# A change to a kernel

A Trainium2 kernel in raw Bass. Each change is traced through the code before it is run; then its result is given, and at the end why.

## The inputs

From the reference program:

~~~python
kernel_name = 'mk_dlrm_tower_d1_rec_r8_7775a5'
~~~

The reference program's inputs, by name, type and shape:

~~~text
r_dense_features: float32 [512, 128]
ids: int32 [512, 26]
tbl_0: float32 [125000, 128]
tbl_1: float32 [12500, 128]
tbl_2: float32 [12500, 128]
tbl_3: float32 [12500, 128]
tbl_4: float32 [1250, 128]
tbl_5: float32 [1250, 128]
tbl_6: float32 [1250, 128]
tbl_7: float32 [1250, 128]
tbl_8: float32 [1000, 128]
tbl_9: float32 [12500, 128]
tbl_10: float32 [1000, 128]
tbl_11: float32 [1000, 128]
tbl_12: float32 [1000, 128]
tbl_13: float32 [1250, 128]
tbl_14: float32 [12500, 128]
tbl_15: float32 [1250, 128]
tbl_16: float32 [1000, 128]
tbl_17: float32 [1250, 128]
tbl_18: float32 [1250, 128]
tbl_19: float32 [12500, 128]
tbl_20: float32 [12500, 128]
tbl_21: float32 [12500, 128]
tbl_22: float32 [1000, 128]
tbl_23: float32 [1000, 128]
tbl_24: float32 [1000, 128]
tbl_25: float32 [1000, 128]
W_top1: float32 [607, 512]
b_top1: float32 [512]
W_top2: float32 [512, 256]
b_top2: float32 [256]
W_top3: float32 [256, 1]
~~~

## The kernel

This version passes the check below.

~~~python
import concourse.bass as bass
from concourse import mybir
from contextlib import ExitStack
BATCH = 512
DIM = 128
TABLES = 26
FEATS = TABLES + 1
ROWS = 128
TILES = BATCH // ROWS
HID1, HID2 = 512, 256
PAIRS = FEATS * (FEATS - 1) // 2
PICKED = [8, 10, 11, 12, 16]
PICKS = len(PICKED)
PICK_VOCAB = 1000
PICK_CHUNKS = 8
PICK_PARTS = PICK_VOCAB // PICK_CHUNKS
PIECES = 2
GATHERED = [i for i in range(TABLES) if i not in PICKED]
FIXED = 1 + PICKS
SLOTS = [0] + [i + 1 for i in PICKED] + [i + 1 for i in GATHERED]
RING = 4
GROUP_SIZES = [4, 4, 4, 3, 2, 2, 1, 1]
GROUPS = [range(sum(GROUP_SIZES[:g]), sum(GROUP_SIZES[:g + 1])) for g in range(len(GROUP_SIZES))]
PAIR_ROWS = FEATS - 1
BUNCH = 16
BUNCHES = ROWS // BUNCH
USES = len(GROUPS) + BUNCHES
assert sum(GROUP_SIZES) == len(GATHERED) and USES % RING == 0 and len(GROUPS) % RING == 0
GROUPS_AFTER_PICK = [(), (0,), (1, 2), (3,), (4, 5, 6, 7)]
QUADS, QUAD = 4, 32
CHUNKS = -(-PAIR_ROWS // QUADS)
H1_TILES = HID1 // 128
H2_TILES = HID2 // 128
def dlrm_tower(nc, dense, ids, ids_picked, tables, w_dense, w_pairs, b1, w2, b2, w3, out):
    fp32 = mybir.dt.float32
    fp32r = mybir.dt.float32r
    i32 = mybir.dt.int32
    ALU = mybir.AluOpType
    ACT = mybir.ActivationFunctionType
    ctx = ExitStack()
    with ctx:
        def sb(name, shape, dt=fp32):
            return ctx.enter_context(nc.sbuf_tensor(name, shape, dt))
        def bank(name):
            return ctx.enter_context(nc.psum_tensor(name, [128, 512], fp32))
        def sem(name):
            return ctx.enter_context(nc.semaphore(name))
        idx = sb("idx", [ROWS, TILES, TABLES], i32)
        emb = sb("emb", [ROWS, len(GATHERED), DIM])
        dense_sb = sb("dense_sb", [ROWS, TILES, DIM])
        fixedT = sb("fixedT", [DIM, FIXED, BATCH])
        embT = sb("embT", [DIM, ROWS, FEATS])
        pick_ids = sb("pick_ids", [PICK_PARTS, PICKS, BATCH], i32)
        vocab = sb("vocab", [PICK_PARTS, PICK_CHUNKS])
        one_hot = [sb(f"one_hot{b}", [PICK_PARTS, PICK_CHUNKS, BATCH], fp32r) for b in range(2)]
        table = sb("table", [PICK_PARTS, PICKS, PICK_CHUNKS * DIM])
        high = [sb(f"high{b}", [PICK_PARTS, PICK_CHUNKS * DIM], fp32r) for b in range(2)]
        low = [sb(f"low{b}", [PICK_PARTS, PICK_CHUNKS * DIM], fp32r) for b in range(2)]
        z = sb("z", [128, CHUNKS, ROWS])
        h1 = sb("h1", [128, H1_TILES, ROWS])
        h2 = sb("h2", [128, H2_TILES, ROWS])
        y = sb("y", [1, BATCH])
        wd_in2 = sb("wd_in2", [DIM, 2, HID1])
        wd_sb = sb("wd_sb", [DIM, HID1])
        wp_sb = sb("wp_sb", [128, CHUNKS, HID1])
        w2_sb = sb("w2_sb", [128, H1_TILES, HID2])
        w3_sb = sb("w3_sb", [128, H2_TILES])
        b1_sb = sb("b1_sb", [128, H1_TILES])
        b2_sb = sb("b2_sb", [128, H2_TILES])
        ident = sb("ident", [128, 128])
        ring = [bank(f"ring{b}") for b in range(RING)]
        ps_h1 = [bank(f"ps_h1{b}") for b in range(2)]
        ps_h2 = [bank(f"ps_h2{m}") for m in range(H2_TILES)]
        ps_y = ps_h2[0][0:1, ROWS:2 * ROWS]
        ps_pick = ps_h2
        ps_dense = ps_h1[0]
        idx0_in = sem("idx0_in")
        idx_in = sem("idx_in")
        dense_in = sem("dense_in")
        pick_ids_in = [sem(f"pick_ids_in{i}") for i in range(PICKS)]
        table_in = [sem(f"table_in{i}") for i in range(PICKS)]
        gathered = [sem(f"gathered{g}") for g in range(len(GROUPS))]
        wd_in = sem("wd_in")
        wp_in = sem("wp_in")
        w2_in = sem("w2_in")
        small_in = sem("small_in")
        ident_clear = sem("ident_clear")
        ident_ready = sem("ident_ready")
        vocab_ready = sem("vocab_ready")
        z_clear = sem("z_clear")
        wd_ready = sem("wd_ready")
        high_ready = sem("high_ready")
        low_ready = sem("low_ready")
        one_hot_ready = sem("one_hot_ready")
        picked = sem("picked")
        dense_turned = sem("dense_turned")
        pick_out = sem("pick_out")
        dense_out = sem("dense_out")
        fixed_placed = sem("fixed_placed")
        filled = sem("filled")
        emptied = [sem(f"emptied{b}") for b in range(RING)]
        h1_sum = sem("h1_sum")
        h1_ready = [sem(f"h1_ready{b}") for b in range(2)]
        h2_sum = sem("h2_sum")
        h2_ready = [sem(f"h2_ready{k}") for k in range(H2_TILES)]
        y_sum = sem("y_sum")
        y_ready = sem("y_ready")
        out_done = sem("out_done")
        block = ctx.enter_context(nc.Block())
        def group_use(t, g):
            return t * USES + g
        def bunch_use(t, i):
            return t * USES + len(GROUPS) + i
        def copy_group(eng, copy, t, g):
            eng.wait_ge(filled, group_use(t, g) + 1)
            k = len(GROUPS[g])
            src = ring[g % RING][:, 0:k * ROWS].rearrange("p (f s) -> p s f", f=k)
            first = FIXED + GROUPS[g][0]
            copy(embT[:, :, first:first + k], src).then_inc(emptied[g % RING], 1)
        def copy_bunch(eng, copy, t, i):
            eng.wait_ge(filled, bunch_use(t, i) + 1)
            src = ring[i % RING][0:PAIR_ROWS, 0:BUNCH * PAIR_ROWS].rearrange("p (s g) -> p g s", g=PAIR_ROWS)
            for j in range(QUADS):
                cols = src[:, j::QUADS, :]
                last = copy(z[QUAD * j:QUAD * j + PAIR_ROWS, 0:cols.shape[1], i * BUNCH:(i + 1) * BUNCH], cols)
            last.then_inc(emptied[i % RING], 1)
        @block.sync
        def _(sp):
            ids_v = ids.rearrange("(t p) f -> p t f", p=ROWS)
            sp.dma_start(idx[:, 0, :], ids_v[:, 0, :]).then_inc(idx0_in, 16)
            for i in range(PICKS):
                if i >= 2:
                    sp.wait_ge(high_ready, i - 1)
                if i:
                    sp.dma_start(pick_ids[:, i, :], ids_picked[i:i + 1, :].to_broadcast([PICK_PARTS, BATCH])
                                 ).then_inc(pick_ids_in[i], 16)
                    sp.dma_start(table[:, i, :], tables[PICKED[i]].rearrange("(p c) d -> p (c d)", c=PICK_CHUNKS)
                                 ).then_inc(table_in[i], 16)
                else:
                    sp.dma_start(dense_sb[:, :, :], dense.rearrange("(t p) d -> p t d", p=ROWS)
                                 ).then_inc(dense_in, 16)
            sp.dma_start(idx[:, 1:TILES, :], ids_v[:, 1:TILES, :]).then_inc(idx_in, 16)
            sp.dma_start(wd_in2[:, :, :], w_dense).then_inc(wd_in, 16)
            sp.wait_ge(high_ready, PICKS - 1)
            for q in range(CHUNKS):
                sp.dma_start(wp_sb[:, q, :], w_pairs[:, q, :]).then_inc(wp_in, 16)
            sp.dma_start(w2_sb[:, :, :], w2.rearrange("(k p) n -> p k n", p=128)).then_inc(w2_in, 16)
            sp.dma_start(w3_sb[:, :], w3).then_inc(small_in, 16)
            sp.dma_start(b1_sb[:, :], b1).then_inc(small_in, 16)
            sp.dma_start(b2_sb[:, :], b2).then_inc(small_in, 16)
            sp.wait_ge(y_ready, TILES)
            sp.dma_start(out.rearrange("b o -> o b"), y[:, :]).then_inc(out_done, 16)
            sp.wait_ge(out_done, 16)
        @block.gpsimd
        def _(pool):
            nc.gpsimd.memset(ident[:, :], 0.0).then_inc(ident_clear, 1)
            nc.gpsimd.iota(vocab[:, :], [[1, PICK_CHUNKS]], base=0, channel_multiplier=PICK_CHUNKS,
                           allow_small_or_imprecise_dtypes=True).then_inc(vocab_ready, 1)
            pool.wait_ge(ident_clear, 1)
            nc.gpsimd.affine_select(out=ident[:, :], in_=ident[:, :], compare_op=ALU.not_equal, fill=1.0,
                                    base=0, pattern=[[-1, 128]], channel_multiplier=1).then_inc(ident_ready, 1)
            nc.gpsimd.memset(z[:, :, :], 0.0).then_inc(z_clear, 1)
            pool.wait_ge(idx0_in, 16)
            for t in range(TILES):
                if t == 1:
                    pool.wait_ge(idx_in, 16)
                for g, feats in enumerate(GROUPS):
                    if t:
                        pool.wait_ge(filled, group_use(t - 1, g) + 1)
                    for k in feats:
                        i = GATHERED[k]
                        pool.indirect_dma_start(emb[:, k, :], None, tables[i],
                                                bass.IndirectOffsetOnAxis(idx[:, t, i:i + 1], 0)
                                                ).then_inc(gathered[g], 16)
        @block.tensor
        def _(pe):
            def transpose_group(t, g):
                if not (isinstance(t, int) and t == 0):
                    pe.wait_ge(gathered[g], (t + 1) * (16 * len(GROUPS[g])))
                    pe.wait_ge(emptied[g % RING], t * (USES // RING) + g // RING)
                else:
                    pe.wait_ge(gathered[g], 16 * len(GROUPS[g]))
                    if g >= RING:
                        pe.wait_ge(emptied[g % RING], g // RING)
                for n, k in enumerate(GROUPS[g]):
                    last = nc.tensor.transpose(ring[g % RING][:, n * ROWS:(n + 1) * ROWS], emb[:, k, :], ident[:, :])
                last.then_inc(filled, 1)
            def pick_table(i):
                pe.wait_ge(high_ready, i + 1)
                if i >= 2:
                    pe.wait_ge(pick_out, i - 1)
                for n, part in enumerate((high[i % 2], low[i % 2])):
                    if n:
                        pe.wait_ge(low_ready, i + 1)
                    for c in range(PICK_CHUNKS):
                        if n == 0:
                            pe.wait_ge(one_hot_ready, i * PICK_CHUNKS + c + 1)
                        last = nc.tensor.matmul(ps_pick[i % 2][:, :], part[:, c * DIM:(c + 1) * DIM],
                                                one_hot[i % 2][:, c, :], start=(c == 0 and n == 0),
                                                stop=(c == PICK_CHUNKS - 1 and n == 1))
                last.then_inc(picked, 1)
            def pair_products(t):
                pe.wait_ge(fixed_placed, t + 1)
                for b in range(RING):
                    pe.wait_ge(emptied[b], bunch_use(t, b) // RING if isinstance(t, int)
                               else t * (USES // RING) + len(GROUPS) // RING)
                for i in range(BUNCHES):
                    if i >= RING:
                        pe.wait_ge(emptied[i % RING], t * (USES // RING) + (len(GROUPS) + i) // RING)
                    for n in range(BUNCH):
                        s = i * BUNCH + n
                        last = nc.tensor.matmul(ring[i % RING][0:PAIR_ROWS, n * PAIR_ROWS:(n + 1) * PAIR_ROWS],
                                                embT[:, s, 0:PAIR_ROWS], embT[:, s, 1:FEATS], start=True, stop=True)
                    last.then_inc(filled, 1)
            def h1_out(n):
                return ps_h1[n // 2][:, (n % 2) * ROWS:(n % 2 + 1) * ROWS]
            def layer1_dense(t):
                pe.wait_ge(fixed_placed, t + 1)
                for n in range(H1_TILES):
                    nc.tensor.matmul(h1_out(n), wd_sb[:, n * 128:(n + 1) * 128], embT[:, :, 0],
                                     start=(n % 2 == 0), stop=False, skip_group_check=True)
            def layer1_pairs(t):
                for b in range(RING):
                    pe.wait_ge(emptied[b], (t + 1) * (USES // RING))
                for n in range(H1_TILES):
                    for q in range(CHUNKS):
                        last = nc.tensor.matmul(h1_out(n), wp_sb[:, q, n * 128:(n + 1) * 128], z[:, q, :],
                                                start=False, stop=(q == CHUNKS - 1), skip_group_check=True)
                    if n % 2:
                        last.then_inc(h1_sum, 1)
            def layer2(t):
                for b in range(2):
                    pe.wait_ge(h1_ready[b], t + 1)
                    for m in range(H2_TILES):
                        for k in (2 * b, 2 * b + 1):
                            last = nc.tensor.matmul(ps_h2[m][:, 0:ROWS], w2_sb[:, k, m * 128:(m + 1) * 128],
                                                    h1[:, k, :], start=(k == 0), stop=(k == H1_TILES - 1))
                        if b:
                            last.then_inc(h2_sum, 1)
            def layer3(t):
                for k in range(H2_TILES):
                    pe.wait_ge(h2_ready[k], t + 1)
                    last = nc.tensor.matmul(ps_y, w3_sb[:, k:k + 1], h2[:, k, :],
                                            start=(k == 0), stop=(k == H2_TILES - 1))
                last.then_inc(y_sum, 1)
            pe.wait_ge(ident_ready, 1)
            pe.wait_ge(dense_in, 16)
            for t in range(TILES):
                last = nc.tensor.transpose(ps_dense[:, t * ROWS:(t + 1) * ROWS], dense_sb[:, t, :], ident[:, :])
            last.then_inc(dense_turned, 1)
            for i in range(PICKS):
                pick_table(i)
                for g in GROUPS_AFTER_PICK[i]:
                    transpose_group(0, g)
            pe.wait_ge(wd_ready, 1)
            pe.wait_ge(wp_in, 16 * CHUNKS)
            pe.wait_ge(w2_in, 16)
            pe.wait_ge(small_in, 48)
            pe.wait_ge(dense_out, 1)
            layer1_dense(0)
            with pe.Fori(0, TILES - 1) as t:
                pair_products(t)
                for g in (0, 1):
                    transpose_group(t + 1, g)
                layer1_pairs(t)
                for g in (2, 3):
                    transpose_group(t + 1, g)
                layer2(t)
                for g in (4, 5):
                    transpose_group(t + 1, g)
                layer1_dense(t + 1)
                layer3(t)
                for g in (6, 7):
                    transpose_group(t + 1, g)
            pair_products(TILES - 1)
            layer1_pairs(TILES - 1)
            layer2(TILES - 1)
            layer3(TILES - 1)
        @block.vector
        def _(dve):
            dve.wait_ge(vocab_ready, 1)
            for i in range(PICKS):
                dve.wait_ge(pick_ids_in[i], 16)
                if i >= 2:
                    dve.wait_ge(picked, i - 1)
                for c in range(PICK_CHUNKS):
                    nc.vector.tensor_scalar(one_hot[i % 2][:, c, :], pick_ids[:, i, :], vocab[:, c:c + 1], None,
                                            ALU.is_equal).then_inc(one_hot_ready, 1)
                dve.wait_ge(high_ready, i + 1)
                nc.vector.tensor_tensor(low[i % 2][:, :], table[:, i, :], high[i % 2][:, :].bitcast(fp32),
                                        ALU.subtract).then_inc(low_ready, 1)
                if i:
                    for g in GROUPS_AFTER_PICK[i - 1]:
                        if g % 2 == 0:
                            copy_group(dve, nc.vector.tensor_copy, 0, g)
            dve.wait_ge(wd_in, 16)
            nc.vector.tensor_tensor(wd_sb[:, :], wd_in2[:, 0, :], wd_in2[:, 1, :], ALU.add).then_inc(wd_ready, 1)
            for g in GROUPS_AFTER_PICK[PICKS - 1]:
                if g % 2 == 0:
                    copy_group(dve, nc.vector.tensor_copy, 0, g)
            dve.wait_ge(z_clear, 1)
            dve.wait_ge(small_in, 48)
            def activate_h1(t):
                dve.wait_ge(h1_sum, t * 2 + 1)
                for n in (0, 1):
                    last = nc.vector.tensor_scalar(h1[:, n, :], ps_h1[0][:, n * ROWS:(n + 1) * ROWS],
                                                   b1_sb[:, n:n + 1], 0.0, ALU.add, ALU.max)
                last.then_inc(h1_ready[0], 1)
            def activate_h2(t):
                dve.wait_ge(h2_sum, t * H2_TILES + 1)
                nc.vector.tensor_scalar(h2[:, 0, :], ps_h2[0][:, 0:ROWS], b2_sb[:, 0:1], 0.0,
                                        ALU.add, ALU.max).then_inc(h2_ready[0], 1)
            def keep_y(t):
                dve.wait_ge(y_sum, t + 1)
                to = y[:, bass.ds(t * ROWS, ROWS)]
                nc.vector.tensor_copy(to, ps_y).then_inc(y_ready, 1)
            with dve.Fori(0, TILES - 1) as t:
                for i in range(0, BUNCHES, 2):
                    copy_bunch(dve, nc.vector.tensor_copy, t, i)
                copy_group(dve, nc.vector.tensor_copy, t + 1, 0)
                activate_h1(t)
                copy_group(dve, nc.vector.tensor_copy, t + 1, 2)
                activate_h2(t)
                copy_group(dve, nc.vector.tensor_copy, t + 1, 4)
                keep_y(t)
                copy_group(dve, nc.vector.tensor_copy, t + 1, 6)
            for i in range(0, BUNCHES, 2):
                copy_bunch(dve, nc.vector.tensor_copy, TILES - 1, i)
            activate_h1(TILES - 1)
            activate_h2(TILES - 1)
            keep_y(TILES - 1)
        @block.scalar
        def _(act):
            act.dma_start(pick_ids[:, 0, :], ids_picked[0:1, :].to_broadcast([PICK_PARTS, BATCH])
                          ).then_inc(pick_ids_in[0], 16)
            act.dma_start(table[:, 0, :], tables[PICKED[0]].rearrange("(p c) d -> p (c d)", c=PICK_CHUNKS)
                          ).then_inc(table_in[0], 16)
            def copy_pick(i):
                act.wait_ge(picked, i + 1)
                nc.scalar.copy(fixedT[:, 1 + i, :], ps_pick[i % 2][:, :]).then_inc(pick_out, 1)
            def place_fixed(t):
                nc.scalar.copy(embT[:, :, 0:FIXED],
                               fixedT[:, :, bass.ds(t * ROWS, ROWS)].rearrange("p f s -> p s f")
                               ).then_inc(fixed_placed, 1)
            for i in range(PICKS):
                act.wait_ge(table_in[i], 16)
                if i >= 2:
                    act.wait_ge(picked, i - 1)
                nc.scalar.copy(high[i % 2][:, :], table[:, i, :]).then_inc(high_ready, 1)
                if i == 1:
                    act.wait_ge(dense_turned, 1)
                    nc.scalar.copy(fixedT[:, 0, :], ps_dense[:, :]).then_inc(dense_out, 1)
                if i >= 1:
                    copy_pick(i - 1)
                    for g in GROUPS_AFTER_PICK[i - 1]:
                        if g % 2:
                            copy_group(act, nc.scalar.copy, 0, g)
            copy_pick(PICKS - 1)
            act.wait_ge(pick_out, PICKS)
            act.wait_ge(dense_out, 1)
            place_fixed(0)
            for g in GROUPS_AFTER_PICK[PICKS - 1]:
                if g % 2:
                    copy_group(act, nc.scalar.copy, 0, g)
            act.wait_ge(z_clear, 1)
            act.wait_ge(small_in, 48)
            def activate_h1(t):
                act.wait_ge(h1_sum, t * 2 + 2)
                for n in (2, 3):
                    last = nc.scalar.activation(h1[:, n, :], ps_h1[1][:, (n - 2) * ROWS:(n - 1) * ROWS],
                                                ACT.Relu, bias=b1_sb[:, n:n + 1])
                last.then_inc(h1_ready[1], 1)
            def activate_h2(t):
                act.wait_ge(h2_sum, t * H2_TILES + 2)
                nc.scalar.activation(h2[:, 1, :], ps_h2[1][:, 0:ROWS], ACT.Relu,
                                     bias=b2_sb[:, 1:2]).then_inc(h2_ready[1], 1)
            with act.Fori(0, TILES - 1) as t:
                for i in range(1, BUNCHES, 2):
                    copy_bunch(act, nc.scalar.copy, t, i)
                act.wait_ge(filled, group_use(t + 1, 0) + 1)
                place_fixed(t + 1)
                copy_group(act, nc.scalar.copy, t + 1, 1)
                activate_h1(t)
                copy_group(act, nc.scalar.copy, t + 1, 3)
                activate_h2(t)
                copy_group(act, nc.scalar.copy, t + 1, 5)
                copy_group(act, nc.scalar.copy, t + 1, 7)
            for i in range(1, BUNCHES, 2):
                copy_bunch(act, nc.scalar.copy, TILES - 1, i)
            activate_h1(TILES - 1)
            activate_h2(TILES - 1)
def lay_out(inputs):
    import numpy as np
    arrays = {"dense": inputs["r_dense_features"], "ids": inputs["ids"]}
    arrays["ids_picked"] = np.asarray(inputs["ids"])[:, PICKED].T
    for i in range(TABLES):
        arrays[f"tbl_{i}"] = inputs[f"tbl_{i}"]
    w1 = np.asarray(inputs["W_top1"])
    arrays["w_dense"] = np.stack([w1[:DIM], w1[DIM + PAIRS:]], axis=1)
    w_pairs = np.zeros((128, CHUNKS, HID1), w1.dtype)
    row = DIM
    for a in range(FEATS):
        for b in range(a + 1, FEATS):
            f, g = sorted((SLOTS.index(a), SLOTS.index(b)))
            q, j = divmod(g - 1, QUADS)
            w_pairs[QUAD * j + f, q] = w1[row]
            row += 1
    arrays["w_pairs"] = w_pairs
    arrays["b1"] = np.asarray(inputs["b_top1"]).reshape(H1_TILES, 128).T
    arrays["w2"] = inputs["W_top2"]
    arrays["b2"] = np.asarray(inputs["b_top2"]).reshape(H2_TILES, 128).T
    arrays["w3"] = np.asarray(inputs["W_top3"]).reshape(H2_TILES, 128).T
    return {name: np.ascontiguousarray(a) for name, a in arrays.items()}
def kernel(**inputs):
    import concourse.bacc as _bacc
    from concourse import mybir as _mybir
    from concourse.bass_utils import run_bass_kernel_spmd as _run
    nc = _bacc.Bacc("TRN2", target_bir_lowering=False, num_devices=1)
    arrays = lay_out(inputs)
    ap = {name: nc.dram_tensor(f"in_{name}", a.shape, _mybir.dt.from_np(a.dtype), kind="ExternalInput").ap()
          for name, a in arrays.items()}
    out = nc.dram_tensor("out_y", (BATCH, 1), _mybir.dt.float32, kind="ExternalOutput").ap()
    dlrm_tower(nc, ap["dense"], ap["ids"], ap["ids_picked"], [ap[f"tbl_{i}"] for i in range(TABLES)], ap["w_dense"], ap["w_pairs"],
               ap["b1"], ap["w2"], ap["b2"], ap["w3"], out)
    r = _run(nc, [{f"in_{name}": a for name, a in arrays.items()}], core_ids=[0])
    return r.results[0]["out_y"]
~~~

## The check

Each version is built for the chip and then run in the instruction-level simulator with its race detector on. The run must end, and the outputs must be finite and agree with the reference within bounds. A version can fail by a data race, a semaphore race, a deadlock, NaN or inf, wrong values, a read of memory that it has not written, or a refusal by the build. The simulator fills memory that was never written with NaN and refuses most reads of bytes that still belong to an earlier tile.

## Change 1, to the kernel above

~~~diff
--- before.py
+++ after.py
@@ -97,6 +97,7 @@
         pick_out = sem("pick_out")
         dense_out = sem("dense_out")
         fixed_placed = sem("fixed_placed")
+        first_placed = sem("first_placed")
         filled = sem("filled")
         emptied = [sem(f"emptied{b}") for b in range(RING)]
         h1_sum = sem("h1_sum")
@@ -131,6 +132,8 @@
             for i in range(PICKS):
                 if i >= 2:
                     sp.wait_ge(high_ready, i - 1)
+                if i == 2:
+                    sp.dma_start(wd_in2[:, :, :], w_dense).then_inc(wd_in, 16)
                 if i:
                     sp.dma_start(pick_ids[:, i, :], ids_picked[i:i + 1, :].to_broadcast([PICK_PARTS, BATCH])
                                  ).then_inc(pick_ids_in[i], 16)
@@ -140,7 +143,6 @@
                     sp.dma_start(dense_sb[:, :, :], dense.rearrange("(t p) d -> p t d", p=ROWS)
                                  ).then_inc(dense_in, 16)
             sp.dma_start(idx[:, 1:TILES, :], ids_v[:, 1:TILES, :]).then_inc(idx_in, 16)
-            sp.dma_start(wd_in2[:, :, :], w_dense).then_inc(wd_in, 16)
             sp.wait_ge(high_ready, PICKS - 1)
             for q in range(CHUNKS):
                 sp.dma_start(wp_sb[:, q, :], w_pairs[:, q, :]).then_inc(wp_in, 16)
@@ -201,6 +203,7 @@
                 last.then_inc(picked, 1)
             def pair_products(t):
                 pe.wait_ge(fixed_placed, t + 1)
+                pe.wait_ge(first_placed, 1)
                 for b in range(RING):
                     pe.wait_ge(emptied[b], bunch_use(t, b) // RING if isinstance(t, int)
                                else t * (USES // RING) + len(GROUPS) // RING)
@@ -215,9 +218,9 @@
             def h1_out(n):
                 return ps_h1[n // 2][:, (n % 2) * ROWS:(n % 2 + 1) * ROWS]
             def layer1_dense(t):
-                pe.wait_ge(fixed_placed, t + 1)
                 for n in range(H1_TILES):
-                    nc.tensor.matmul(h1_out(n), wd_sb[:, n * 128:(n + 1) * 128], embT[:, :, 0],
+                    nc.tensor.matmul(h1_out(n), wd_sb[:, n * 128:(n + 1) * 128],
+                                     fixedT[:, 0, bass.ds(t * ROWS, ROWS)],
                                      start=(n % 2 == 0), stop=False, skip_group_check=True)
             def layer1_pairs(t):
                 for b in range(RING):
@@ -250,14 +253,15 @@
             last.then_inc(dense_turned, 1)
             for i in range(PICKS):
                 pick_table(i)
+                if i == PICKS - 2:
+                    pe.wait_ge(wd_ready, 1)
+                    pe.wait_ge(dense_out, 1)
+                    layer1_dense(0)
                 for g in GROUPS_AFTER_PICK[i]:
                     transpose_group(0, g)
-            pe.wait_ge(wd_ready, 1)
             pe.wait_ge(wp_in, 16 * CHUNKS)
             pe.wait_ge(w2_in, 16)
             pe.wait_ge(small_in, 48)
-            pe.wait_ge(dense_out, 1)
-            layer1_dense(0)
             with pe.Fori(0, TILES - 1) as t:
                 pair_products(t)
                 for g in (0, 1):
@@ -280,6 +284,10 @@
         def _(dve):
             dve.wait_ge(vocab_ready, 1)
             for i in range(PICKS):
+                if i == PICKS - 1:
+                    dve.wait_ge(wd_in, 16)
+                    nc.vector.tensor_tensor(wd_sb[:, :], wd_in2[:, 0, :], wd_in2[:, 1, :],
+                                            ALU.add).then_inc(wd_ready, 1)
                 dve.wait_ge(pick_ids_in[i], 16)
                 if i >= 2:
                     dve.wait_ge(picked, i - 1)
@@ -289,16 +297,6 @@
                 dve.wait_ge(high_ready, i + 1)
                 nc.vector.tensor_tensor(low[i % 2][:, :], table[:, i, :], high[i % 2][:, :].bitcast(fp32),
                                         ALU.subtract).then_inc(low_ready, 1)
-                if i:
-                    for g in GROUPS_AFTER_PICK[i - 1]:
-                        if g % 2 == 0:
-                            copy_group(dve, nc.vector.tensor_copy, 0, g)
-            dve.wait_ge(wd_in, 16)
-            nc.vector.tensor_tensor(wd_sb[:, :], wd_in2[:, 0, :], wd_in2[:, 1, :], ALU.add).then_inc(wd_ready, 1)
-            for g in GROUPS_AFTER_PICK[PICKS - 1]:
-                if g % 2 == 0:
-                    copy_group(dve, nc.vector.tensor_copy, 0, g)
-            dve.wait_ge(z_clear, 1)
             dve.wait_ge(small_in, 48)
             def activate_h1(t):
                 dve.wait_ge(h1_sum, t * 2 + 1)
@@ -353,15 +351,17 @@
                 if i >= 1:
                     copy_pick(i - 1)
                     for g in GROUPS_AFTER_PICK[i - 1]:
-                        if g % 2:
-                            copy_group(act, nc.scalar.copy, 0, g)
+                        copy_group(act, nc.scalar.copy, 0, g)
+            act.wait_ge(pick_out, PICKS - 1)
+            act.wait_ge(dense_out, 1)
+            nc.scalar.copy(embT[:, :, 0:PICKS], fixedT[:, 0:PICKS, 0:ROWS].rearrange("p f s -> p s f")
+                           ).then_inc(first_placed, 1)
+            act.wait_ge(picked, PICKS)
+            nc.scalar.copy(embT[:, :, PICKS], ps_pick[(PICKS - 1) % 2][:, 0:ROWS]).then_inc(fixed_placed, 1)
+            for g in GROUPS_AFTER_PICK[PICKS - 1]:
+                copy_group(act, nc.scalar.copy, 0, g)
             copy_pick(PICKS - 1)
             act.wait_ge(pick_out, PICKS)
-            act.wait_ge(dense_out, 1)
-            place_fixed(0)
-            for g in GROUPS_AFTER_PICK[PICKS - 1]:
-                if g % 2:
-                    copy_group(act, nc.scalar.copy, 0, g)
             act.wait_ge(z_clear, 1)
             act.wait_ge(small_in, 48)
             def activate_h1(t):
~~~

### Trace

**Step 1. The hunks in order.**
- New semaphore `first_placed`.
- SP: the `wd_in2` DMA moves from after the `idx` load to trip i = 2.
- PE `pair_products`: adds `pe.wait_ge(first_placed, 1)`.
- PE `layer1_dense`: drops the `fixed_placed` wait. The moving operand becomes `fixedT[:, 0, bass.ds(t * ROWS, ROWS)]` instead of `embT[:, :, 0]`.
- PE prologue: `layer1_dense(0)`, with its `wd_ready` and `dense_out` waits, moves between `pick_table(3)` and the transpose of group 3.
- DVE: the `wd_sb` add moves to the start of trip i = 4.
- DVE: the tile-0 even group copies, the old add and `dve.wait_ge(z_clear, 1)` disappear.
- ACT: copies all eight groups of tile 0. Places slots 0..4 of `embT` from `fixedT` and slot 5 from `ps_pick[0]`. `copy_pick(4)` comes later.

**Step 2. Early `wd_in2` load and add.** At i = 2 SP waits `high_ready` 1, then issues the load. ACT gives that increment once `table_in[0]` arrives from its own DMA. DVE waits `wd_in` 16 and adds into `wd_sb`, then increments `wd_ready`. `wd_in2` and `wd_sb` have no earlier users. The add keeps its earlier operand shapes, [128, 512], all in SBUF from partition 0. Nothing is unordered here.

**Step 3. Can the prologue stall?**
- PE after `pick_table(3)` wants `wd_ready` 1. DVE reaches the add after its i = 3 work: `pick_ids_in[3]`, `picked` 2, `high_ready` 4. ACT reaches `high_ready` 4 after `picked` 2, `copy_pick(1)` and group 0 (`filled` 1). PE gives `filled` 1 after `pick_table(1)`.
- ACT at i = 3 then needs `picked` 3 and `filled` 2 and 3. PE issues these after `pick_table(2)`, before needing `high_ready` 4.
- ACT at i = 4 waits `picked` 3, gives `high_ready` 5, waits `picked` 4, then `filled` 4 for group 3. PE passes `layer1_dense(0)` and gives it.
- `pick_table(4)` needs `high_ready` 5, `pick_out` 3, `one_hot_ready` up to 40 and `low_ready` 5. DVE at i = 4 needs only `wd_in`, `pick_ids_in[4]` and `picked` 3.
- Groups 4..7 need `emptied[0..3]` at 1, from ACT's copies of groups 0..3.

Every wait is met, so there is no cycle.

**Step 4. `layer1_dense` operands and banks.** `fixedT[:, 0, ...]` is fp32, 128 partitions by 128 contiguous columns. All 512 columns are written by ACT's `ps_dense` copy before `dense_out`, and PE waits for that. At t = 0 the output is `ps_h1[0]`, which is `ps_dense`; its one reader is that same ACT copy. n = 0 starts bank 0 and clears its bits. n = 1 then overwrites disjoint columns, and n = 2, 3 do the same in bank 1. `pick_table(4)` uses `ps_h2[0]`, another bank. In loop trips 0 to 2, `layer1_dense(t + 1)` follows `layer2(t)`, which waited for both `h1_ready` semaphores, so the readers of `ps_h1` are finished.

**Step 5. Placement of tile 0.** `pick_out` 4 covers `copy_pick` 0..3, so `fixedT[:, 0:5]` is written (dense and four picks). The copy gives `first_placed`. Then `picked` 5 covers `ps_pick[(5-1)%2]`, bank `ps_h2[0]`, and slot 5 is filled. The slots are 0..4 plus 5, and FIXED is 6. Both outputs are SBUF and ScalarE may read PSUM. `pair_products(0)` waits both semaphores and `emptied[b]` at 8 // 4 = 2, so slots 6..26 are in too.

**Step 6. Is `copy_pick(4)` too late?** It reads `ps_h2[0]` after `fixed_placed`. `layer2(0)` writes that bank after `h1_ready[0]`, a DVE semaphore. Before that, `layer1_pairs(0)` waits `emptied[1]` at 4. ACT supplies that increment from `copy_bunch`, issued after `act.wait_ge(pick_out, PICKS)`. That wait closes the suspicion, and it also covers `place_fixed(1)` reading slot 5.

**Step 7. Two engines on one semaphore.** `emptied[0]` now gets 1 and 2 from ACT (groups 0 and 4), then 3 and 4 from DVE bunches 0 and 4. DVE needs `filled` 9 for the first of these, and PE gives 9 only after waiting `emptied[0]` 2. Later trips are DVE only. No wait can be met by the wrong increment. DVE's `embT` writes for tile 1 come after `filled` 17, past PE's reads and ACT's tile-0 writes.

**Step 8. The removed `z_clear` wait.** Pool writes all of `z`: `nc.gpsimd.memset(z[:, :, :], 0.0).then_inc(z_clear, 1)`. DVE writes `z[0:26, ...]` and the other quads in `copy_bunch(0, 0)`. What orders the memset before that write?
- DVE's waits before it are `vocab_ready` (given before the memset), `pick_ids_in`, `picked`, `high_ready`, `wd_in`, `small_in` and `filled` 9.
- PE gives `filled` 9 after `fixed_placed`, `first_placed` and `emptied` 2. ACT gives all of these before its own `act.wait_ge(z_clear, 1)`. So ACT's wait does not reach DVE's first bunch.
- The remaining path is Pool's gathers, issued after the memset, then `gathered[g]`, PE and `filled`. The gather increments show that the gathers landed. They do not carry completion of the earlier memset. The Trainium skill's GPSIMD reference says consecutive Pool instructions are no barrier between the Q7 cores: one core may go on while others still write. `idx0_in` is an SP DMA and says nothing of the memset.

So DVE's first `z` writes (bunches 0 and 2) have no ordering against Pool's memset. Bunches 4 and 6 wait for `filled` 13 and 15, behind `emptied` counts. `emptied[1]` 3 comes from ACT after its `z_clear` wait, so PE order covers bunch 6 but not bunches 0 and 2.

**Step 9. Would values show it?** The memset covers 7 * 128 elements per partition near the start, long before `filled` 9. PE's later reads of `z` are ordered through ACT's `emptied` increments. The numbers would most likely be right; what remains is the unordered write pair.

**Step 10. Weighing.** Placement, banks, operands and semaphore counts close. The remaining fault is the write-write pair on `z` between Pool's memset and DVE's `copy_bunch(0, 0)`, which only Pool issue order separates. The forecast is that the race detector reports it. Some doubt remains that the detector may accept Pool's order through the gathers.

Verdict before the run: it fails with a data race (chance of passing: 35 in 100).

### Result

The version failed with a data race.

~~~text
RaceCondition: Single-core race (core 0)
WRITE(z) without proper synchronization with prior op WRITE(z) which is Pool instruction #9, but this WRITE is only synchronized with Pool instructions through #8.
Prior Instruction I-90 :  PL Memset out=[dt.float32@z_set:[[896, 128], [1, 896]]] mode=Const constant=0  update:S[z_clear]++1
Current Instruction I-1070 : DVE TensorCopy wait:S[filled]>=R[DVE_tmp_1067] out=[dt.float32@z_set:[[896, 26], [128, 7], [1, 16]]] in=[dt.float32@ring0_set:[[512, 26], [4, 7], [26, 16]]] 
~~~

## Trying a fix

Step 8 found this fault. Its pair is the message's: Pool's `Memset` of `z` (I-90), which updates `z_clear`, against DVE's `TensorCopy` I-1070, which waits on `filled`. DVE is synchronized with Pool only through #8; the memset is #9. DVE itself needs `z_clear` before its first bunch.

~~~diff
--- before.py
+++ after.py
@@ -298,4 +298,5 @@
                 nc.vector.tensor_tensor(low[i % 2][:, :], table[:, i, :], high[i % 2][:, :].bitcast(fp32),
                                         ALU.subtract).then_inc(low_ready, 1)
+            dve.wait_ge(z_clear, 1)
             dve.wait_ge(small_in, 48)
             def activate_h1(t):
~~~

The restored wait stands before every `copy_bunch` of DVE, so the memset of `z` has completed before bunches 0 and 2. Pool gives `z_clear` once, needing only its own earlier work, so no cycle can form. What could still show is a fault that the first stop hid: `emptied` fed by two engines, the late `copy_pick(4)`, or the `fixedT` operand inside the loop. Steps 4, 6 and 7 close these, so passing is likely. Chance of passing: 93 in 100.

The patched version passed the check.

The run confirms that the restored wait orders DVE's `z` writes behind the memset; the patched version was not run on a chip. The patch cures the fault. It gives up the freedom of DVE's first bunches to start before the memset has completed, and keeps every move of the change. Both engines that copy into `z` now wait for `z_clear` themselves, so no other place needs mending. The other hunks passed together; none was tested alone.

## Why change 1 failed

The deciding rule, from the message, is that a write must be synchronized with a prior write of the same bytes by another engine. Before the change DVE's own wait for the memset's increment protected these lines. On a chip, the Trainium skill's GPSIMD page says that completion does not hold back the next Pool instruction. A late zero would erase pair products, but much work lies between; harm is unclear and not run.

The trace in hindsight. The trace's forecast was right, and step 8 decided it by listing DVE's waits before the first `z` write and following them back through PE and ACT. Step 3's "DVE at i = 4 needs only `wd_in`, `pick_ids_in[4]` and `picked` 3" holds for the one-hot compares but not for the whole trip: `dve.wait_ge(high_ready, i + 1)` also asks for 5 before the `low` write. ACT supplies it, so no stall follows. Step 8 gives no reason for bunch 4: PE gives its `filled` 13 behind `emptied[0]` 3, which comes from DVE, so it has no path from the memset either. The result settles the doubt of step 10: the checker does not accept Pool's order through the gathers. The patched version passed, so no other fault that the check can see lay behind the first.

To carry over. When a change moves copies from one engine to another and deletes the waits around them, check each deleted wait against every later read or write of that engine. A wait on another engine helps only if something raised after it reaches that access.
